# A change to a kernel

A Trainium2 kernel in raw Bass. Each change is traced through the code before it is run; then its result is given, and at the end why.

## The inputs

From the reference program:

~~~python
kernel_name = 'mk_adaln_attn_ffn_d4_seqx_r8_a2a9c1'
~~~

The reference program's inputs, by name, type and shape:

~~~text
x: float32 [4, 256, 256]
fside_BxSxS_0: float32 [4, 256, 256]
cond_512: float32 [4, 64]
L0_cond_w: float32 [256]
L0_cond_u: float32 [256]
L0_attn_w_qkv: float32 [256, 768]
L0_attn_b_qkv: float32 [768]
L0_attn_w_out: float32 [256, 256]
L0_attn_b_out: float32 [256]
L0_cond2_w: float32 [256]
L0_cond2_u: float32 [256]
L0_ffn_gate_w: float32 [16, 256]
L0_ffn_w13: float32 [16, 352, 256]
L0_ffn_w2: float32 [16, 256, 176]
L0_ffn_sw13: float32 [704, 256]
L0_ffn_sw2: float32 [256, 352]
L1_cond_w: float32 [256]
L1_cond_u: float32 [256]
L1_attn_key: float32 [2, 256, 256]
L1_attn_value: float32 [2, 256, 256]
L1_attn_Wqkv: float32 [768, 256]
L1_attn_Wproj: float32 [256, 256]
L1_attn_bproj: float32 [256]
L1_cond2_w: float32 [256]
L1_cond2_u: float32 [256]
L1_ffn_router_w: float32 [8, 256]
L1_ffn_gate_w: float32 [8, 176, 256]
L1_ffn_up_w: float32 [8, 176, 256]
L1_ffn_down_w: float32 [8, 256, 176]
L2_cond_w: float32 [256]
L2_cond_u: float32 [256]
L2_attn_A: float32 [256, 64]
L2_attn_B: float32 [256, 64]
L2_attn_C_w: float32 [256, 256]
L2_attn_C_b: float32 [256]
L2_attn_D_w: float32 [256, 256]
L2_attn_D_b: float32 [256]
L2_attn_log_delta: float32 [256]
L2_cond2_w: float32 [256]
L2_cond2_u: float32 [256]
L2_ffn_w_gate: float32 [1024, 256]
L2_ffn_w_up: float32 [1024, 256]
L2_ffn_w_down: float32 [256, 1024]
L2_ffn_ln_weight: float32 [1024]
L3_cond_w: float32 [256]
L3_cond_u: float32 [256]
L3_attn_Wq: float32 [256, 512]
L3_attn_Wk: float32 [256, 256]
L3_attn_Wv: float32 [256, 256]
L3_attn_Wo: float32 [512, 256]
L3_cond2_w: float32 [256]
L3_cond2_u: float32 [256]
L3_ffn_Wg: float32 [8, 256, 256]
L3_ffn_Wu: float32 [8, 256, 256]
L3_ffn_Wd: float32 [8, 256, 256]
L3_ffn_Ga: float32 [2, 256, 64]
L3_ffn_Gb: float32 [2, 64, 256]
L3_ffn_Ua: float32 [2, 256, 64]
L3_ffn_Ub: float32 [2, 64, 256]
L3_ffn_Da: float32 [2, 256, 64]
L3_ffn_Db: float32 [2, 64, 256]
L3_ffn_Wr: float32 [256, 8]
L3_ffn_temperature: float32 [1]
~~~

## The kernel

This version passes the check below. Parts that the changes do not touch are left out, as marked.

~~~python
from contextlib import ExitStack
import numpy as np
import concourse.bass as bass
from concourse import mybir
F32 = mybir.dt.float32
F32R = mybir.dt.float32r
BF16 = mybir.dt.bfloat16
ALU = mybir.AluOpType
ACT = mybir.ActivationFunctionType
AX = mybir.AxisListType
P = 128
B, T, C = 4, 256, 256
N = B * T
KC = C // P
HALF = N // 2
HEADS, SLOT = 16, 32
GROUPS = HEADS * SLOT // P
# ... lines 18 to 26 left out
ATTN_COLS = 2 * GROUPS * P + C
# ... lines 28 to 34 left out
def build(nc, io, out):
    ctx = ExitStack()
    with ctx:
# ... lines 38 to 41 left out
        banks = ctx.enter_context(nc.psum_tensor("bank", [P, 8, 512], F32))
        bank = [banks[:, i, :] for i in range(8)]
# ... lines 44 to 71 left out
        turn_bias = sb("turn_bias", [P, 2, GROUPS])
# ... lines 73 to 77 left out
        sum_rows = sb("sum_rows", [P, GROUPS, P])
        sum_pick = sb("sum_pick", [P, GROUPS, P])
        slot_one = sb("slot_one", [P, 1])
        v_sb = sb("v_sb", [P, 2, HEADS * SLOT])
# ... lines 82 to 109 left out
        sum_cols = sb("sum_cols", [P, GROUPS, SLOT])
        route = prob_mem[:, 0:7 * TILES * 16].rearrange("p (i c) -> p i c", i=7)
        qk = c_rows[:, :, :].rearrange("p a (b t) -> p (a b) t", t=T)
# ... lines 113 to 180 left out
        def den_dve(dve, o, e=None):
            n, b = UNITS[o]
            tok = slice(b * T, b * T + T)
# ... lines 184 to 304 left out
        def setup_pool(pool):
# ... lines 306 to 329 left out
            for g in range(GROUPS):
                pool.memset(sum_cols[:, g, g::GROUPS], 1.0).then_inc(const_p, 1)
                split = sum_rows[:, g, :].rearrange("p (j d) -> p j d", d=SLOT)
                pool.affine_select(out=split, in_=split, compare_op=ALU.not_equal, fill=1.0, base=-g,
                                   pattern=[[-SLOT, P // SLOT], [0, SLOT]], channel_multiplier=1).then_inc(const_p, 1)
                split = sum_pick[:, g, g::GROUPS].rearrange("p (j i) -> p j i", j=P // SLOT)
                pool.affine_select(out=split, in_=split, compare_op=ALU.not_equal, fill=1.0, base=-16,
                                   pattern=[[-SLOT, P // SLOT], [0, SLOT // GROUPS]], channel_multiplier=1).then_inc(const_p, 1)
# ... lines 338 to 340 left out
            for b in range(1, B):
                tok = slice(b * T, b * T + T)
# ... lines 343 to 374 left out
        def setup_act(act):
# ... lines 376 to 388 left out
            for half in range(2):
                tok = slice(half * HALF, half * HALF + HALF)
# ... lines 391 to 404 left out
        def values_act(act, b):
            tok = slice(b * T, b * T + T)
            act.activation(side[:, :, tok], side[:, :, tok], ACT.Identity, scale=gscale[:, 0, b:b + 1]).then_inc(setup_a, 1)
        def setup_dve(dve):
# ... lines 409 to 438 left out
            dve.memset(v_sb[:, :, 16::SLOT], 1.0).then_inc(slot_v, 1)
            dve.tensor_reduce(slot_one[:, :], ident[:, 16::SLOT], AX.X, ALU.add).then_inc(slot_v, 1)
# ... lines 441 to 487 left out
        n_scores = sem("n_scores")
        n_maxed = sem("n_maxed")
        n_turned = sem("n_turned")
        n_added = sem("n_added")
        n_scores_t = sem("n_scores_t")
        n_exp = sem("n_exp")
# ... lines 494 to 502 left out
        class SoftmaxAttention:
            PAIRS = (0, 2, 1, 3)
            TURN = (2, 3, 0, 1)
            BIAS = {"L0": 2 * GROUPS, "L1": 2 * GROUPS + KC}
            def __init__(self, name, gate, units, x_ready, x_value, first, causal):
                self.name, self.gate, self.units = name, gate, units
                self.x_ready, self.x_value = x_ready, x_value
                self.first, self.causal = first, causal
                self.W = 384 if causal else 512
                self.p_t = [prob_mem[:, 4 * self.W * i:4 * self.W * i + 4 * self.W].rearrange("p (j k) -> p j k", j=4) for i in range(2)]
                self.keys = ((0, 0, 0), (1, P if causal else 0, T))
                self.queries = ((0, 0, P if causal else T), (1, P if causal else T, T))
                self.maxes = act_s[:, 0, :].rearrange("p (i h c) -> p i h c", i=2, h=2)
                self.inv = act_s[:, 1, 0:T]
                self.tanh = work[:, 2:4, :] if causal else prob_mem[:, 0:2 * N].rearrange("p (k t) -> p k t", k=KC)
            def mixed(self, b):
                return attn_t if self.causal else work[:, b, :].rearrange("p (g t) -> p g t", t=T)
            def proj_pe(self, pe, b, n):
                f = self.first + b
                if n == 0:
                    pe.wait_ge(n_gated, f + 1)
                    if b:
                        pe.wait_ge(n_maxed, 8 * f)
                if n == 2 and b:
                    pe.wait_ge(n_added, 4 * f)
                if n == 2 and b == 0 and not self.causal:
                    pe.wait_ge(F0.x_done, 4)
                if n == 3:
                    pe.wait_ge(n_copied, 4 * f + 3)
                pair, to = self.PAIRS[n], (bank[0], bank[1], bank[7], bank[7])[n]
                for g in range(2):
                    for kc in range(KC):
                        mm = pe.matmul(to[:, g * T:g * T + T], w_attn[:, kc, (pair * 2 + g) * P:(pair * 2 + g + 1) * P],
                                       self.inputs(b)[:, kc, :], start=(kc == 0), stop=(kc == KC - 1))
                mm.then_inc(n_proj, 1)
            def values_pe(self, pe, b):
                pe.wait_ge(n_added, 4 * (self.first + b) + 1)
                for tt in range(2):
                    for kc in range(KC):
                        mm = pe.matmul(bank[7][:, tt * C:tt * C + C], self.inputs(b)[:, kc, tt * P:tt * P + P],
                                       w_attn[:, kc, 2 * GROUPS * P:ATTN_COLS], start=(kc == 0), stop=(kc == KC - 1))
# ... lines 544 to 550 stand in the diff
                if p:
                    pe.wait_ge(n_maxed, 8 * f + p)
# ... lines 553 to 563 stand in the diff
                if g == 0:
                    pe.wait_ge(n_copied, 4 * f + 4)
                if g == 1:
                    pe.wait_ge(n_v_ready, f + 1)
                if g == 2 and b:
                    pe.wait_ge(n_normed, 2 * f - 1)
                if g == 3 and b:
                    if self.causal:
                        pe.wait_ge(n_x_done, f)
                    else:
                        pe.wait_ge(n_normed, 2 * f)
                if g >= 2 and b == 0:
                    pe.wait_ge(n_added, 4 * f + g)
# ... lines 577 to 592 stand in the diff
                if self.causal:
                    pe.wait_ge(n_masked, 4 * f + g + 1)
                else:
                    pe.wait_ge(n_exp, 4 * f + g + 1)
                if g == 0:
                    pe.wait_ge(n_v_ready, f + 1)
                if g % 2 == 0 and 2 * f + g // 2:
                    pe.wait_ge(n_ctx, 2 * f + g // 2)
                p = self.p_t[g % 2]
                for k, q0, at in self.keys:
                    for j in range(4):
                        v0 = (4 * g + j) * SLOT
                        mm = pe.matmul(bank[6][SLOT * j:SLOT * j + SLOT, g % 2 * T + q0:g % 2 * T + T], v_sb[:, k, v0:v0 + SLOT],
                                       p[:, j, at:at + T - q0], start=(k == 0), stop=(k == 1), tile_position=(0, SLOT * j))
                mm.then_inc(n_mixed, 1)
            def sums_pe(self, pe, b):
                f = self.first + b
                pe.wait_ge(n_ctx, 2 * f + 2)
                pe.wait_ge(n_added, 4 * f + 6 if b + 1 < B else 4 * f + 4)
                for g in range(GROUPS):
                    mm = pe.matmul(bank[7][:, 0:T], sum_pick[:, g, :], self.mixed(b)[:, g, :], start=(g == 0), stop=(g == GROUPS - 1))
                mm.then_inc(n_sums, 1)
            def spread_bank(self, b, half):
                return bank[6] if half and b + 1 == B else bank[7]
            def spread_pe(self, pe, b, half):
                f = self.first + b
                pe.wait_ge(n_inv, f + 1)
                if half and b + 1 < B:
                    pe.wait_ge(n_added, 4 * f + 7)
                for g in range(2):
                    mm = pe.matmul(self.spread_bank(b, half)[:, g * T:g * T + T], sum_rows[:, 2 * half + g, :], self.inv, start=True, stop=True)
                mm.then_inc(n_spread, 1)
            def out_at(self, b, m):
                return bank[7][:, m * T:m * T + T]
            def out_pe(self, pe, b):
# ... lines 628 to 630 left out
                for m in range(KC):
                    for ch in range(GROUPS):
                        mm = pe.matmul(self.out_at(b, m), w_out[:, ch, m * P:m * P + P], attn_t[:, ch, :],
                                       start=(ch == 0), stop=(ch == GROUPS - 1))
                mm.then_inc(n_out, 1)
            def tanh_act(self, act):
                if not self.causal:
                    for half in range(2):
                        act.wait_ge(self.x_ready, self.x_value + 2 * half)
                        tok = slice(half * HALF, half * HALF + HALF)
                        act.activation(self.tanh[:, :, tok], x[:, :, tok], ACT.Tanh, scale=0.5).then_inc(n_tanh, 1)
                    act.preload_act_table_set("natural_log_exp_and_others")
            def inputs(self, b):
                return hb if self.causal else G[:, G_SLOT[self.gate], :, b * T:b * T + T]
            def heads_act(self, act, b, n):
                if self.causal:
                    return
                f, pair = self.first + b, self.PAIRS[n]
                act.wait_ge(n_proj, 4 * f + n + 1)
                if n < 2 and b:
                    act.wait_ge(n_scores_t, 4 * f - 2)
                if n >= 2 and b:
                    act.wait_ge(n_scores_t, 4 * f)
                src, dst = (bank[0], bank[1], bank[7], bank[7])[n], qk[:, pair * 2:pair * 2 + 2, :]
# ... lines 655 to 659 left out
            def exp_act(self, act, b, g):
                i = 4 * (self.first + b) + g
                act.wait_ge(n_scores_t, i + 1)
                if i >= 2:
                    act.wait_ge(n_mixed, i - 1)
                act.activation(self.p_t[g % 2], banks[:, 2:6, 0:self.W], ACT.Exp).then_inc(n_exp, 1)
            def ctx_act(self, act, b, half):
                f = self.first + b
                act.wait_ge(n_mixed, 4 * f + 2 * half + 2)
                if half == 0 and b and self.causal:
# ... lines 670 to 691 left out
            def gate_dve(self, dve, b):
                g = G[:, G_SLOT[self.gate], :, b * T:b * T + T]
                dve.wait_ge(n_tanh, self.first // 2 + b // 2 + 1)
                dve.wait_ge(g_done, UNITS.index((self.gate, b)) + 1)
                if self.causal and b:
                    dve.wait_ge(n_vproj, b)
                dve.scalar_tensor_tensor(out=hb[:, :, :] if self.causal else g, in0=self.tanh[:, :, b * T:b * T + T], scalar=1.0,
                                         in1=g, op0=ALU.add, op1=ALU.mult).then_inc(n_gated, 1)
            def values_dve(self, dve, b):
                f = self.first + b
                dve.wait_ge(n_vproj, f + 1)
                if f:
                    dve.wait_ge(n_mixed, 4 * f)
                dst = v_sb[:, :, :].rearrange("p t (h s) -> p t h s", s=SLOT)[:, :, :, 0:16]
                src = bank[7].rearrange("p (t h e) -> p t h e", t=2, e=16)
                if self.causal:
                    for tt in range(2):
                        v = dve.tensor_tensor(dst[:, tt], src[:, tt], bias_v[:, :].rearrange("p (h e) -> p h e", e=16), ALU.add)
                else:
                    for tt in range(2):
                        v = dve.tensor_copy(dst[:, tt], src[:, tt])
                v.then_inc(n_v_ready, 1)
            def rope_dve(self, dve, b, n):
                if not self.causal:
# ... lines 716 to 718 left out
                if b:
                    dve.wait_ge(n_scores_t, 4 * b - 2 if n < 2 else 4 * b)
                src = (bank[0], bank[1], bank[7], bank[7])[n]
                for g in range(2):
                    r = dve.scalar_tensor_tensor(out=qk[:, 2 * pair + g, :], in0=src[:, g * T:g * T + T],
# ... lines 724 to 726 left out
            def turn_weights_pool(self, pool):
                pool.wait_ge(attn_w["L0"], 16)
                w = [w_attn[:, kc, 0:2 * GROUPS * P].rearrange("p (h s) -> p h s", s=SLOT) for kc in range(KC)]
# ... lines 730 to 738 left out
            def tables_dve(self, dve):
# ... lines 740 to 744 left out
                rows = ([0] * 21 + [16] * 8 + [0] * 3, [0] * 17 + [21] * 4 + [0] * 4 + [21] * 4 + [0] * 3)
                sines = work[:, 1, 0:2 * T].rearrange("p (i t) -> p i t", i=2)
                dve.wait_ge(slot_v, 3)
                dve.stream_shuffle(turn_rows[:, 0:1], slot_one[:, :], rows[0]).then_inc(n_tab, 1)
                for i in range(2):
                    dve.stream_shuffle(turn_bias[:, i, :], bias_attn[:, i * GROUPS:i * GROUPS + GROUPS], bias[i]).then_inc(n_tab, 1)
# ... lines 751 to 753 left out
                dve.stream_shuffle(turn_rows[:, 1:2], turn_rows[:, 0:1], rows[1]).then_inc(n_tab, 1)
# ... lines 755 to 761 left out
            def max_dve(self, dve, b, p):
                f, g = self.first + b, p // 2
                dve.wait_ge(n_scores, 8 * f + p + 1)
# ... lines 765 to 767 left out
                to = self.maxes[:, g % 2, :, SLOT * j + 16:SLOT * j + 64:SLOT]
                if self.causal:
                    for q, at, keys in self.queries:
                        r = dve.tensor_reduce(to[:, q, :], banks[:, 0:2, at:at + keys], AX.X, ALU.max, negate=True)
# ... lines 772 to 775 left out
            def add_dve(self, dve, b, g):
                dve.wait_ge(n_turned, 4 * (self.first + b) + g + 1)
                q = qk[:, g, :]
                dve.tensor_tensor(q, bank[7][:, 0:T], q, ALU.add).then_inc(n_added, 1)
            def inv_dve(self, dve, b):
                dve.wait_ge(n_sums, self.first + b + 1)
                dve.reciprocal(self.inv, bank[7][:, 0:T]).then_inc(n_inv, 1)
            def norm_dve(self, dve, b, half):
                dve.wait_ge(n_spread, 2 * (self.first + b) + half + 1)
                m = self.mixed(b)[:, 2 * half:2 * half + 2, :]
                dve.tensor_tensor(m, self.spread_bank(b, half).rearrange("p (g t) -> p g t", g=2), m, ALU.mult).then_inc(n_normed, 1)
            def tail_dve(self, dve, b):
                dve.wait_ge(n_out, self.first + b + 1)
# ... lines 789 to 793 left out
            def mask_pool(self, pool, b, g):
                if not self.causal:
                    return
                pool.wait_ge(n_exp, 4 * b + g + 1)
# ... lines 798 to 802 left out
            def pool(self, pool):
                if not self.causal:
                    pool.wait_ge(self.x_ready, self.x_value)
                    pool.memset(act_s[:, 0, :], 0.0).then_inc(n_zeroed, 1)
                for b in range(B):
                    if b:
                        self.mask_pool(pool, b - 1, 3)
                    self.mask_pool(pool, b, 0)
                    self.sum_pool(pool, b, 0)
                    self.mask_pool(pool, b, 1)
                    self.mask_pool(pool, b, 2)
                    self.sum_pool(pool, b, 1)
                    if not self.causal and b == B - 2:
                        for p in (0, 1):
                            F1.gu_pool(pool, p)
                            F1.d_pool(pool, p)
                self.mask_pool(pool, B - 1, 3)
            def sum_pool(self, pool, b, i):
                if i < len(self.units[b]):
                    sum_pool(pool, self.units[b][i])
        class CausalAttention(SoftmaxAttention):
            def pe(self, pe):
                pe.wait_ge(attn_w[self.name], 16)
                pe.wait_ge(const_p, CONSTS)
                pe.wait_ge(w_turned, 12)
                pe.wait_ge(n_zeroed, 1)
                self.proj_pe(pe, 0, 0)
                self.proj_pe(pe, 0, 1)
# ... lines 831 to 869 stand in the diff
                self.mix_pe(pe, B - 1, 3)
                self.sums_pe(pe, B - 1)
                F0.gate_pe(pe, 0, 0)
                self.spread_pe(pe, B - 1, 0)
                F0.up_pe(pe, 0, 0)
                self.spread_pe(pe, B - 1, 1)
                F0.logits_pe(pe, 0)
                self.out_pe(pe, B - 1)
            def act(self, act):
                act.wait_ge(misc_in, 16 * 3)
                self.tanh_act(act)
                for b in range(B):
                    self.units_exp_act(act, b, 0)
                    if b:
                        self.exp_act(act, b - 1, 3)
                    self.scale_act(act, b, 0, 0)
                    self.scale_act(act, b, 0, 1)
                    if b:
                        self.ctx_act(act, b - 1, 1)
                    self.exp_act(act, b, 0)
                    if b == 0:
                        act.wait_ge(n_gated, self.first + 1)
# ... lines 892 to 895 left out
                    self.scale_act(act, b, 1, 1)
                    self.ctx_act(act, b, 0)
                    self.units_exp_act(act, b, 1)
                    self.inv_act(act, b, 1)
                self.exp_act(act, B - 1, 3)
                F0.tanh_act(act, 0)
                self.ctx_act(act, B - 1, 1)
            def dve(self, dve):
                dve.wait_ge(misc_in, 16 * 3)
                dve.wait_ge(n_zeroed, 1)
                self.gate_dve(dve, 0)
                keys_dve(dve)
                self.tables_dve(dve)
                dve.wait_ge(n_tab, 11)
                self.rope_dve(dve, 0, 0)
                self.rope_dve(dve, 0, 1)
                for b in range(B):
                    self.max_dve(dve, b, 0)
                    self.rope_dve(dve, b, 2)
                    self.scan_dve(dve, b, 0, False, 0)
                    self.max_dve(dve, b, 1)
                    self.scan_dve(dve, b, 0, False, 1)
                    self.rope_dve(dve, b, 3)
                    self.max_dve(dve, b, 2)
                    self.add_dve(dve, b, 0)
                    self.scan_dve(dve, b, 0, True, 0)
                    self.max_dve(dve, b, 3)
                    self.scan_dve(dve, b, 0, True, 1)
                    self.values_dve(dve, b)
                    self.max_dve(dve, b, 4)
                    self.add_dve(dve, b, 1)
                    self.den_dve(dve, b, 0)
                    if b:
                        self.inv_dve(dve, b - 1)
                    self.max_dve(dve, b, 5)
                    if b:
                        self.norm_dve(dve, b - 1, 0)
                    self.made_dve(dve, b, 0)
                    self.max_dve(dve, b, 6)
                    self.add_dve(dve, b, 2)
                    self.scan_dve(dve, b, 1, False, 0)
                    if b:
                        self.norm_dve(dve, b - 1, 1)
                    self.scan_dve(dve, b, 1, False, 1)
                    self.max_dve(dve, b, 7)
                    if b + 1 < B:
                        self.gate_dve(dve, b + 1)
                    if b:
                        self.tail_dve(dve, b - 1)
                    self.scan_dve(dve, b, 1, True, 0)
                    self.add_dve(dve, b, 3)
                    self.scan_dve(dve, b, 1, True, 1)
                    self.den_dve(dve, b, 1)
                    if b + 1 < B:
                        self.rope_dve(dve, b + 1, 0)
                        self.rope_dve(dve, b + 1, 1)
                    self.made_dve(dve, b, 1)
                F0.gate_h_dve(dve, 0)
                F0.low_h_dve(dve, 0)
                self.inv_dve(dve, B - 1)
                self.norm_dve(dve, B - 1, 0)
                self.norm_dve(dve, B - 1, 1)
                self.tail_dve(dve, B - 1)
        class OpenAttention(SoftmaxAttention):
            def pe(self, pe):
                pe.wait_ge(attn_w[self.name], 32)
                pe.wait_ge(n_zeroed, 2)
                self.proj_pe(pe, 0, 0)
                self.proj_pe(pe, 0, 1)
# ... lines 965 to 1001 stand in the diff
                self.mix_pe(pe, B - 1, 2)
                self.mix_pe(pe, B - 1, 3)
                self.sums_pe(pe, B - 1)
                self.out_pe(pe, 1, range(B - 1))
                self.spread_pe(pe, B - 1, 0)
                self.spread_pe(pe, B - 1, 1)
                self.out_pe(pe, 0, (B - 1,))
                self.out_pe(pe, 1, (B - 1,))
                self.out_pe(pe, 2, range(B))
                self.out_pe(pe, 3, range(B))
            def out_at(self, tb, m):
                return bank[2 * tb + m][:, 0:T] if tb < 2 else bank[2 * tb + 1][:, m * T:m * T + T]
            def out_pe(self, pe, tb, sources):
                if sources[0] == 0 and tb == 0:
                    pe.wait_ge(n_maxed, 8 * (self.first + B))
                if sources[-1] == B - 1:
                    pe.wait_ge(n_normed, 2 * (self.first + B) - 1 + tb // 2)
                else:
                    pe.wait_ge(n_normed, 2 * (self.first + B) - 2)
                for m in range(KC):
# ... lines 1022 to 1026 left out
            def act(self, act):
# ... lines 1028 to 1030 left out
                for b in range(B):
# ... lines 1032 to 1040 left out
                    if b == 0:
                        act.wait_ge(n_gated, self.first + B)
# ... lines 1043 to 1047 left out
                    self.ctx_act(act, b, 0)
                    self.scale_act(act, b, 1, 1)
                    self.units_exp_act(act, b, 1)
                    if b + 1 < B:
                        self.heads_act(act, b + 1, 0)
                        self.heads_act(act, b + 1, 1)
                    if b + 1 == B:
                        self.exp_act(act, b, 3)
                    self.inv_act(act, b, 1)
                    if b == B - 2:
                        for p in (0, 1):
                            F1.split_gu_act(act, p)
                            F1.split_d_act(act, p)
                self.ctx_act(act, B - 1, 1)
                F1.tanh_act(act, 0)
            def dve(self, dve):
                dve.wait_ge(n_zeroed, 2)
                for b in range(B):
                    self.max_dve(dve, b, 0)
                    self.scan_dve(dve, b, 0, False, 0)
                    if b == 0:
                        self.gate_dve(dve, 1)
                    self.max_dve(dve, b, 1)
                    self.scan_dve(dve, b, 0, False, 1)
                    self.max_dve(dve, b, 2)
                    self.scan_dve(dve, b, 0, True, 0)
                    self.add_dve(dve, b, 0)
                    self.max_dve(dve, b, 3)
                    self.scan_dve(dve, b, 0, True, 1)
                    if b == 0:
                        self.gate_dve(dve, 2)
                        self.gate_dve(dve, 3)
                    self.values_dve(dve, b)
                    self.add_dve(dve, b, 1)
                    self.max_dve(dve, b, 4)
                    self.den_dve(dve, b, 0)
                    if b:
                        self.inv_dve(dve, b - 1)
                    self.max_dve(dve, b, 5)
                    self.made_dve(dve, b, 0)
                    if b:
                        self.norm_dve(dve, b - 1, 0)
                    self.max_dve(dve, b, 6)
                    self.add_dve(dve, b, 2)
                    self.scan_dve(dve, b, 1, False, 0)
                    if b:
                        self.norm_dve(dve, b - 1, 1)
                    self.max_dve(dve, b, 7)
                    self.scan_dve(dve, b, 1, False, 1)
                    self.add_dve(dve, b, 3)
                    self.scan_dve(dve, b, 1, True, 0)
                    self.scan_dve(dve, b, 1, True, 1)
                    self.den_dve(dve, b, 1)
                    self.made_dve(dve, b, 1)
                self.inv_dve(dve, B - 1)
                self.norm_dve(dve, B - 1, 0)
                self.norm_dve(dve, B - 1, 1)
                self.tail_dve(dve, 0)
                self.tail_dve(dve, 1)
                F1.gate_h_dve(dve, 0)
                self.tail_dve(dve, 2)
                F1.low_h_dve(dve, 0)
                self.tail_dve(dve, 3)
        ROPE32 = list(range(16, 32)) + list(range(16))
        c_tanh = sem("c_tanh")
        c_gated = sem("c_gated")
        c_vproj = sem("c_vproj")
# ... lines 1115 to 1129 left out
        class CappedAttention:
            PAIRS = (0, 2, 1, 3)
            WIDE = 384
            def __init__(self, gate, made, x_ready, x_value):
                self.gate, self.made = gate, made
                self.x_ready, self.x_value = x_ready, x_value
                self.qk = (qk, h.rearrange("p k (a t) -> p (k a) t", t=T))
# ... lines 1137 to 1140 left out
            def values_pe(self, pe, b):
# ... lines 1142 to 1146 left out
                for tt in range(2):
                    for kc in range(KC):
                        mm = pe.matmul(bank[4][:, tt * C:tt * C + C], hb[:, kc, tt * P:tt * P + P],
                                       w_attn[:, kc, 2 * GROUPS * P:ATTN_COLS], start=(kc == 0), stop=(kc == KC - 1))
# ... lines 1151 to 1168 left out
            def at(self, n):
                return slice(4, 6) if n == 0 else slice(2 * n - 2, 2 * n)
            def scores_pe(self, pe, b, g):
                if g in (0, 2):
                    pe.wait_ge(c_rope, 12 * b + (8 if g == 0 else 12))
                if 4 * b + g:
                    pe.wait_ge(c_cap, 4 * b + g)
                m = self.qk[b % 2]
                for k, q0, at in self.KEYS:
                    for j in range(4):
                        rows = slice(SLOT * j, SLOT * j + SLOT)
                        mm = pe.matmul(bank[j][:, at:at + T - q0], m[rows, GROUPS + g // 2, k * P:k * P + P], m[rows, g, q0:T],
                                       start=True, stop=True, tile_position=(SLOT * j, 0))
                mm.then_inc(c_scores, 1)
            def mix_pe(self, pe, b, g):
                i = 4 * b + g
                pe.wait_ge(c_masked, i + 1)
                if i:
                    pe.wait_ge(c_ctx, i)
                if g == 0:
                    pe.wait_ge(c_v_ready, b + 1)
                    if b:
                        pe.wait_ge(c_inv, b)
                p = self.p_t[i % 2]
                for k, q0, at in self.KEYS:
                    for j in range(4):
                        rows, v0 = slice(SLOT * j, SLOT * j + SLOT), b % 2 * C + (4 * (g // 2) + j) * SLOT
                        pe.matmul(bank[6][rows, q0:T], v_sb[:, k, v0:v0 + SLOT], p[:, j, at:at + T - q0],
                                  start=(k == 0), stop=(k == 1), tile_position=(0, SLOT * j))
                for k, q0, at in self.KEYS:
                    for j in range(4):
                        rows = slice(SLOT * j, SLOT * j + SLOT)
                        mm = pe.matmul(bank[7][rows, q0:T], sum_cols[:, g, :], p[:, j, at:at + T - q0],
                                       start=(g == 0 and k == 0), stop=(g == 3 and k == 1), tile_position=(0, SLOT * j))
                mm.then_inc(c_mixed, 1)
            def spread_pe(self, pe, b):
                pe.wait_ge(c_inv, b + 1)
                if b < B - 1:
                    pe.wait_ge(c_copied, 3 * (b + 1) + 3)
                else:
                    pe.wait_ge(c_x_done, b)
                for half in range(2):
                    for g in range(2):
                        mm = pe.matmul(bank[4 + half][:, g * T:g * T + T], sum_rows[:, 2 * half + g, :], self.SUM_INV,
                                       start=True, stop=True)
                    mm.then_inc(c_spread, 1)
            def out_pe(self, pe, b):
# ... lines 1216 to 1218 left out
                for m in range(KC):
                    for ch in range(GROUPS):
                        mm = pe.matmul(bank[4][:, m * T:m * T + T], w_out[:, ch, m * P:m * P + P], self.mixed[b % 2][:, ch, :],
                                       start=(ch == 0), stop=(ch == GROUPS - 1))
                mm.then_inc(c_out, 1)
            def pe(self, pe):
# ... lines 1225 to 1228 left out
                for b in range(B):
                    self.scores_pe(pe, b, 0)
                    if b:
                        self.mix_pe(pe, b - 1, 3)
                    self.scores_pe(pe, b, 1)
                    if b:
                        self.spread_pe(pe, b - 1)
# ... lines 1236 to 1240 left out
                    self.mix_pe(pe, b, 0)
                    self.scores_pe(pe, b, 2)
                    if b + 1 < B:
                        self.heads_pe(pe, b + 1, 1)
                    self.mix_pe(pe, b, 1)
                    self.scores_pe(pe, b, 3)
                    if b + 1 < B:
                        self.heads_pe(pe, b + 1, 2)
                    self.mix_pe(pe, b, 2)
                self.mix_pe(pe, B - 1, 3)
                self.spread_pe(pe, B - 1)
# ... lines 1252 to 1258 left out
            def heads_act(self, act, b, n):
# ... lines 1260 to 1263 left out
                act.activation(self.qk[b % 2][:, self.at(n), :], src.rearrange("p (g t) -> p g t", g=2), ACT.Copy)\
# ... lines 1265 to 1318 left out
            def values_dve(self, dve, b):
                dve.wait_ge(c_vproj, b + 1)
                if b >= 2:
                    dve.wait_ge(c_mixed, 4 * (b - 1))
                dve.tensor_copy(v_sb[:, :, b % 2 * C:b % 2 * C + C], bank[4].rearrange("p (t c) -> p t c", t=2)).then_inc(c_v_ready, 1)
            def rope_dve(self, dve, b, n):
                at = 12 * b + 4 * n
                dst = self.qk[b % 2][:, self.at(n), :]
# ... lines 1327 to 1351 left out
            def dve(self, dve):
                self.gate_dve(dve, 0)
                self.values_dve(dve, 0)
                for n in range(3):
                    self.rope_dve(dve, 0, n)
                for b in range(B):
# ... lines 1358 to 1364 left out
                    if b + 1 < B:
                        self.values_dve(dve, b + 1)
# ... lines 1367 to 1384 left out
            def pool(self, pool):
                for b in range(B):
                    for g in range(GROUPS):
# ... lines 1388 to 1424 left out
        class Experts:
            PERIOD = 10
            def __init__(self, name, gate, order, plain, experts, rows, units, unit_from, x_ready, x_value, route_at, sources, before, k):
                self.before = before
                self.name, self.gate, self.order, self.plain, self.E, self.rows = name, gate, order, plain, experts, rows
# ... lines 1430 to 1444 left out
                first = c_rows[:, 0, :].rearrange("p (k t) -> p k t", k=KC) if name == "L3" else h[:, :, 0:HALF]
                self.h = (first, h[:, :, HALF:N])
# ... lines 1447 to 1450 left out
            def pieces(self, p):
                r0 = self.order[p] * P
                return [(max(e * self.rows, r0) - r0, min((e + 1) * self.rows, r0 + P) - r0, e)
                        for e in range(self.E) if e * self.rows < r0 + P and (e + 1) * self.rows > r0]
# ... lines 1455 to 1517 left out
            def rows_pe(self, pe, p, half, n):
                tok = slice(half * HALF, half * HALF + HALF)
                for kc in range(KC):
                    w = slice((2 * n + kc) * P, (2 * n + kc) * P + P)
# ... lines 1522 to 1527 left out
            def down_pe(self, pe, p, half):
# ... lines 1529 to 1536 left out
                for m in range(KC):
                    w = slice(m * P, m * P + P)
# ... lines 1539 to 1553 left out
            def turn_pe(self, pe):
                L, E = self, self.E
                if L.plain:
                    pe.wait_ge(L.act_lo, L.count(1, 0))
                pe.wait_ge(L.r_step, L.route_steps)
                for half in range(2):
                    for tt in range(4):
                        mm = pe.transpose(bank[L.turn_banks[half]][0:E, tt * P:tt * P + P],
                                          route[:, 0, (half * 4 + tt) * E:(half * 4 + tt + 1) * E], ident[:, :])
                    mm.then_inc(L.c_turned, 1)
# ... lines 1564 to 1572 left out
            def pe(self, pe):
# ... lines 1574 to 1582 left out
                if L.plain:
# ... lines 1584 to 1587 left out
                    L.turn_pe(pe)
# ... lines 1589 to 1593 left out
                else:
                    if L.name == "L1":
                        L.turn_pe(pe)
                    L.gate_up_pe(pe, 1, 0)
                    L.gate_up_pe(pe, 1, 1)
                    if L.name == "L3":
                        L.turn_pe(pe)
# ... lines 1601 to 1817 left out
            def low_h_dve(self, dve, half):
                L, tok = self, slice(half * HALF, half * HALF + HALF)
# ... lines 1820 to 1995 left out
        C_B, D_B, LOG_DELTA, DECAY, AB = (slice(KC * i, KC * i + KC) for i in range(5))
        def mixer_pe(pe):
            pe.wait_ge(cd_w, 16)
            for half in range(2):
                tok = slice(half * HALF, half * HALF + HALF)
                pe.wait_ge(mixer_gated, half + 1)
                for m in range(KC):
                    for col, first in ((C, 4), (0, 0)):
                        if half == 0 and m and first == 0:
                            pe.wait_ge(lora_add, 10)
                        for kc in range(KC):
                            mm = pe.matmul(bank[first + 2 * m + half][:, :], w_attn[:, kc, col + m * P:col + m * P + P],
                                           h[:, kc, tok], start=(kc == 0), stop=(kc == KC - 1))
                        mm.then_inc(mixer_mm, 1)
        def mixer_act(act):
            act.wait_ge(rest_in, 16 * 4)
            for half in range(2):
                tok = slice(half * HALF, half * HALF + HALF)
# ... lines 2014 to 2026 left out
        def mixer_gate_dve(dve, half):
            tok = slice(half * HALF, half * HALF + HALF)
# ... lines 2029 to 2031 left out
        def mixer_dve(dve):
# ... lines 2033 to 2036 left out
            for half in range(2):
                tok = slice(half * HALF, half * HALF + HALF)
# ... lines 2039 to 2084 left out
        def bit_tanh_act(act, half):
            tok = slice(half * HALF, half * HALF + HALF)
            act.wait_ge(mixer_x, 2 * half + 2)
            act.activation(h[:, :, tok], x[:, :, tok], ACT.Tanh, scale=0.5).then_inc(bit_tanh, 1)
        def bit_gate_dve(dve, half):
            tok = slice(half * HALF, half * HALF + HALF)
# ... lines 2091 to 2207 left out
        def scales_pool(pool, half):
            at = slice(4 * half, 4 * half + 4)
# ... lines 2210 to 2237 left out
        def bit_dve(dve):
            def scales(half):
                at, base = slice(4 * half, 4 * half + 4), BIT_STEPS[half]
# ... lines 2241 to 2345 left out
        def _(sp):
# ... lines 2347 to 2363 left out
            for g in range(6):
                at, odd = (g // 2 * C, g % 2) if g < 4 else (g * C - 2 * C, 0)
                for kc in range(KC):
                    sp.dma_start(w_attn[:, kc, g * P:g * P + P].rearrange("p (j e) -> p j e", e=SLOT),
                                 io["L3_w_attn"][:, kc, at:at + C].rearrange("p (j r e) -> p r j e", r=2, e=SLOT)[:, odd])\
                      .then_inc(attn_w["L3"], 16)
            sp.dma_start(w_attn[:, :, 4 * C:5 * C], io["L3_w_attn"][:, :, 4 * C:5 * C]).then_inc(attn_w["L3"], 16)
            for g in range(GROUPS):
                for j in range(4):
                    to, at = SLOT * j, SLOT * (2 * (j % 2) + g % 2)
                    sp.dma_start(w_out[to:to + SLOT, g, :], io["L3_w_out"][at:at + SLOT, g // 2 * 2 + j // 2, :])\
# ... lines 2375 to 2431 left out
def padded_heads(w):
    full = np.zeros((w.shape[0], HEADS, SLOT), w.dtype)
    full[:, :, :w.shape[2]] = w
    return full.reshape(w.shape[0], HEADS * SLOT)
def expert_chunks(gate, up, down):
    rows = gate.shape[0]
    chunks = -(-rows // P)
    out = np.zeros((chunks + 1, P, 768), gate.dtype)
    for n, w in enumerate((gate, up)):
        full = np.zeros((chunks * P, C), w.dtype)
        full[:rows] = w
        out[:chunks, :, n * 256:n * 256 + 256] = full.reshape(chunks, P, KC, P).transpose(0, 3, 2, 1).reshape(chunks, P, 256)
    full = np.zeros((chunks * P, C), down.dtype)
    full[:rows] = down
    out[:chunks, :, 512:] = full.reshape(chunks, P, C)
    return out
def rope_tables():
    tab = np.zeros((SLOT, 4, T), np.float32)
    tab[:, 0] = 1.0
    for first, dims in ((0, 4), (2, 32)):
# ... lines 2452 to 2454 left out
        tab[0:half, first], tab[half:dims, first] = np.cos(angle), np.cos(angle)
        tab[0:half, first + 1], tab[half:dims, first + 1] = -np.sin(angle), np.sin(angle)
    return np.tile(tab, (P // SLOT, 1, 1))
def kernel(**inputs):
# ... lines 2459 to 2480 left out
    arrays["attn_bias"] = np.concatenate(
        [padded_heads(b0[:, :, 0]).reshape(GROUPS, P).T, padded_heads(b0[:, :, 1]).reshape(GROUPS, P).T,
# ... lines 2483 to 2520 left out
~~~

## The check

Each version is built for the chip and then run in the instruction-level simulator with its race detector on. The run must end, and the outputs must be finite and agree with the reference within bounds. A version can fail by a data race, a semaphore race, a deadlock, NaN or inf, wrong values, a read of memory that it has not written, or a refusal by the build. The simulator fills memory that was never written with NaN and refuses most reads of bytes that still belong to an earlier tile. The race detector takes semaphore waits and drains, with what follows from them, as order. Queue order serves between TensorE's matmuls and transposes, except in the row-tile case below; on another engine it does not order a compute instruction's write after an earlier compute instruction's read, whatever the distance. It also counts as data races, when nothing orders them, two engines on one PSUM bank and 32-partition quadrant, reads included; two matmuls from different row tiles of one tiling mode into one bank and quadrant; and two Pool instructions in which different Q7 cores both read or both write the same 16 partitions, the cores being counted from each operand's start partition. A wait on an engine's compute instruction covers its earlier compute instructions. Most reads of SBUF or PSUM bytes last written under another tensor's name are refused, padding included.

## Change 1, to the kernel above

~~~diff
--- before.py
+++ after.py
@@ -544,7 +544,7 @@
                 mm.then_inc(n_vproj, 1)
             def heads(self, p):
                 return ((i, (2 * p + i) // 4, slice(SLOT * ((2 * p + i) % 4), SLOT * ((2 * p + i) % 4) + SLOT)) for i in range(2))
-            def scores_pe(self, pe, b, p):
+            def scores_wait(self, pe, b, p):
                 f = self.first + b
                 if p in (0, 4):
                     pe.wait_ge(n_copied, 4 * f + p // 2 + 2)
@@ -553,11 +553,26 @@
                 if self.causal:
                     for i in range(2):
                         pe.matmul(bank[i][:, 0:384], ident_bf[:, :], negmask[:, :], start=True, stop=False)
-                for q, at, keys in self.queries:
-                    for i, g, rows in self.heads(p):
-                        mm = pe.matmul(bank[i][:, at:at + keys], qk[rows, g, q * P:q * P + P], qk[rows, GROUPS + g, 0:keys],
-                                       start=not self.causal, stop=q == 1 or not self.causal, tile_position=(rows.start, 0))
+            def scores_part(self, pe, p, part):
+                q, at, keys = self.queries[part]
+                for i, g, rows in self.heads(p):
+                    mm = pe.matmul(bank[i][:, at:at + keys], qk[rows, g, q * P:q * P + P], qk[rows, GROUPS + g, 0:keys],
+                                   start=not self.causal, stop=q == 1 or not self.causal, tile_position=(rows.start, 0))
+                return mm
+            def scores_pe(self, pe, b, p):
+                self.scores_wait(pe, b, p)
+                for part in range(2):
+                    mm = self.scores_part(pe, p, part)
                 mm.then_inc(n_scores, 1)
+            def both_pe(self, pe, b, p):
+                self.scores_t_wait(pe, b, p // 2 - 1, p % 2 == 0)
+                self.scores_wait(pe, b, p)
+                for part in range(2):
+                    mm = self.scores_part(pe, p, part)
+                    mt = self.scores_t_part(pe, p // 2 - 1, part, (0, 1) if p % 2 else (2, 3))
+                mm.then_inc(n_scores, 1)
+                if p % 2:
+                    mt.then_inc(n_scores_t, 1)
             def turn_pe(self, pe, b, g):
                 f = self.first + b
                 pe.wait_ge(n_maxed, 8 * f + 2 * g + 2)
@@ -577,16 +592,23 @@
                 for q in range(2):
                     mm = pe.transpose(bank[7][:, q * P:q * P + P], self.maxes[:, g % 2, q, :], ident[:, :])
                 mm.then_inc(n_turned, 1)
+            def scores_t_wait(self, pe, b, g, first):
+                i = 4 * (self.first + b) + g
+                if first:
+                    pe.wait_ge(n_added, i + 1)
+                    if i:
+                        pe.wait_ge(n_exp, i)
+            def scores_t_part(self, pe, g, part, heads):
+                k, q0, at = self.keys[part]
+                for j in heads:
+                    rows = slice(SLOT * j, SLOT * j + SLOT)
+                    mm = pe.matmul(bank[2 + j][:, at:at + T - q0], qk[rows, GROUPS + g, k * P:k * P + P],
+                                   qk[rows, g, q0:T], start=True, stop=True, tile_position=(SLOT * j, 0))
+                return mm
             def scores_t_pe(self, pe, b, g):
-                i = 4 * (self.first + b) + g
-                pe.wait_ge(n_added, i + 1)
-                if i:
-                    pe.wait_ge(n_exp, i)
-                for k, q0, at in self.keys:
-                    for j in range(4):
-                        rows = slice(SLOT * j, SLOT * j + SLOT)
-                        mm = pe.matmul(bank[2 + j][:, at:at + T - q0], qk[rows, GROUPS + g, k * P:k * P + P],
-                                       qk[rows, g, q0:T], start=True, stop=True, tile_position=(SLOT * j, 0))
+                self.scores_t_wait(pe, b, g, True)
+                for part in range(2):
+                    mm = self.scores_t_part(pe, g, part, range(4))
                 mm.then_inc(n_scores_t, 1)
             def mix_pe(self, pe, b, g):
                 f = self.first + b
@@ -831,39 +853,38 @@
                 for b in range(B):
                     if b:
                         self.scores_t_pe(pe, b - 1, 3)
+                    if b:
                         self.mix_pe(pe, b - 1, 2)
                     self.scores_pe(pe, b, 0)
                     self.proj_pe(pe, b, 2)
                     self.scores_pe(pe, b, 1)
                     self.proj_pe(pe, b, 3)
-                    self.scores_pe(pe, b, 2)
                     if b:
                         self.mix_pe(pe, b - 1, 3)
                     self.turn_pe(pe, b, 0)
-                    self.scores_pe(pe, b, 3)
                     self.values_pe(pe, b)
-                    self.scores_pe(pe, b, 4)
+                    self.both_pe(pe, b, 2)
+                    if b:
+                        self.sums_pe(pe, b - 1)
+                    self.both_pe(pe, b, 3)
                     self.turn_pe(pe, b, 1)
-                    self.scores_t_pe(pe, b, 0)
-                    if b:
-                        self.sums_pe(pe, b - 1)
-                    self.scores_pe(pe, b, 5)
                     if b:
                         self.spread_pe(pe, b - 1, 0)
-                    self.scores_pe(pe, b, 6)
-                    self.scores_t_pe(pe, b, 1)
+                    self.mix_pe(pe, b, 0)
+                    self.both_pe(pe, b, 4)
+                    if b:
+                        self.spread_pe(pe, b - 1, 1)
+                    self.both_pe(pe, b, 5)
                     self.turn_pe(pe, b, 2)
-                    self.mix_pe(pe, b, 0)
-                    if b:
-                        self.spread_pe(pe, b - 1, 1)
-                    self.scores_pe(pe, b, 7)
-                    self.scores_t_pe(pe, b, 2)
                     if b:
                         self.out_pe(pe, b - 1)
                     self.mix_pe(pe, b, 1)
+                    self.both_pe(pe, b, 6)
+                    self.both_pe(pe, b, 7)
                     self.turn_pe(pe, b, 3)
                     if b + 1 < B:
                         self.proj_pe(pe, b + 1, 0)
+                    if b + 1 < B:
                         self.proj_pe(pe, b + 1, 1)
                 self.scores_t_pe(pe, B - 1, 3)
                 self.mix_pe(pe, B - 1, 2)
@@ -965,37 +986,36 @@
                 for b in range(B):
                     if b:
                         self.scores_t_pe(pe, b - 1, 3)
+                    if b:
                         self.mix_pe(pe, b - 1, 2)
                     self.proj_pe(pe, b, 2)
                     self.scores_pe(pe, b, 0)
                     self.proj_pe(pe, b, 3)
                     self.scores_pe(pe, b, 1)
-                    self.scores_pe(pe, b, 2)
                     if b:
                         self.mix_pe(pe, b - 1, 3)
                     self.turn_pe(pe, b, 0)
-                    self.scores_pe(pe, b, 3)
                     self.values_pe(pe, b)
-                    self.scores_pe(pe, b, 4)
+                    self.both_pe(pe, b, 2)
+                    if b:
+                        self.sums_pe(pe, b - 1)
+                    self.both_pe(pe, b, 3)
                     self.turn_pe(pe, b, 1)
-                    self.scores_t_pe(pe, b, 0)
-                    if b:
-                        self.sums_pe(pe, b - 1)
-                    self.scores_pe(pe, b, 5)
-                    self.scores_t_pe(pe, b, 1)
-                    self.scores_pe(pe, b, 6)
                     if b:
                         self.spread_pe(pe, b - 1, 0)
                     self.mix_pe(pe, b, 0)
+                    self.both_pe(pe, b, 4)
+                    if b:
+                        self.spread_pe(pe, b - 1, 1)
+                    self.both_pe(pe, b, 5)
                     self.turn_pe(pe, b, 2)
-                    if b:
-                        self.spread_pe(pe, b - 1, 1)
-                    self.scores_pe(pe, b, 7)
-                    self.scores_t_pe(pe, b, 2)
+                    self.mix_pe(pe, b, 1)
+                    self.both_pe(pe, b, 6)
+                    self.both_pe(pe, b, 7)
                     self.turn_pe(pe, b, 3)
-                    self.mix_pe(pe, b, 1)
                     if b + 1 < B:
                         self.proj_pe(pe, b + 1, 0)
+                    if b + 1 < B:
                         self.proj_pe(pe, b + 1, 1)
                 self.scores_t_pe(pe, B - 1, 3)
                 self.out_pe(pe, 0, range(B - 1))
~~~

### Trace

1. The diff, hunk by hunk.
 - Hunk at 544: `scores_pe` is split into `scores_wait` and `scores_part`. A new `both_pe(b, p)` interleaves score matmuls (banks 0, 1) with transposed-score matmuls of group p//2-1 (banks 2 to 5). Semaphores: n_copied, n_maxed, n_scores, n_scores_t.
 - Hunk at 577: `scores_t_pe` is split into `scores_t_wait` (n_added, n_exp) and `scores_t_part` (banks 2+j).
 - Hunk at 831: the TensorE order of `CausalAttention.pe` changes. `scores_pe` 2 to 7 become `both_pe` 2 to 7, `scores_t_pe` 0 to 2 are absorbed, and mix, sums, spread and out calls move.
 - Hunk at 965: the same for `OpenAttention.pe`.
 - No hunk touches the `act`, `dve` or `pool` lists, nor `max_dve` or `add_dve`.

2. Does the split itself keep the old meaning? `scores_pe` still waits, then runs both parts and increments n_scores on the last score matmul. The old loop `for q, at, keys in self.queries` equals `part` 0 and 1. `scores_t_pe` calls the wait with `True`, then both parts with `range(4)`, and increments n_scores_t once. Calls left in the old form are equivalent.

3. Row tiles inside `both_pe`. For p=2, `heads(2)` gives heads 4 and 5: g=1, rows 0:32 and 32:64, into banks 0 and 1. The transposed part uses heads (2, 3), rows 64:96 and 96:128, into banks 4 and 5. For p=3 the scores use rows 64:128 into banks 0 and 1, and the transposed part uses heads (0, 1) into banks 2 and 3. Bank 2+j only ever receives row tile j from these calls, and the two streams share no bank in one call. Could p=3 meet p=2 in bank 0 from another row tile? `pe.wait_ge(n_maxed, 8 * f + p)` requires the max of p=2, which waited for the scores of p=2, so those are apart. No bank conflict comes out of the interleaving.

4. The increments. In `both_pe` n_scores is attached to the last score matmul, with the last transposed matmuls issued after it. A wait on an instruction covers the earlier ones, so the readers of banks 0 and 1 are served. n_scores_t is raised only at odd p on `mt`, after heads (2, 3) of the preceding even call. One increment per group remains: groups 0, 1, 2 at p = 3, 5, 7 and group 3 through `scores_t_pe`. Both counters rise from TensorE alone, in order; the counts per sample, 8 and 4, match the consumers.

5. Moved waits: the first trip of `CausalAttention`, b=0, f=0. TensorE now issues `scores_pe(0)`, `proj_pe(2)`, `scores_pe(1)`, `proj_pe(3)`, `turn_pe(0)`, `values_pe`, then `both_pe(2)`. The early part: n_scores reaches 1 and then 2. `turn_pe(0, 0)` waits `n_maxed, 8 * f + 2 * g + 2`, that is 2, and n_copied 4. VectorE supplies these: `max_dve(0)`, `rope_dve(2)`, `max_dve(1)` and `rope_dve(3)` are listed in that order, with scans between. So the turn runs and n_turned can become 1.

6. Next on TensorE is `values_pe(pe, 0)`, whose first line is `pe.wait_ge(n_added, 4 * (self.first + b) + 1)`, so n_added must be 1. Who raises it? Among the printed lines only `add_dve`, with `.then_inc(n_added, 1)`. The VectorE list after `rope_dve(b, 3)` reads:
 `self.max_dve(dve, b, 2)`
 `self.add_dve(dve, b, 0)`
 So `max_dve(0, 2)` stands before the first add in one in-order queue.

7. What does `max_dve(0, 2)` need? `dve.wait_ge(n_scores, 8 * f + p + 1)` gives n_scores >= 3. The third increment of n_scores belongs to the scores of p=2. Before the change `scores_pe(pe, b, 2)` stood ahead of `turn_pe(b, 0)`, which met that wait. Now p=2 is scored only in `both_pe(pe, b, 2)`, behind `values_pe` in the TensorE queue. At that point n_scores is 2.

8. The cycle: TensorE waits in `values_pe` for n_added = 1. The add is queued on VectorE behind `max_dve(0, 2)`, which waits for n_scores = 3. That increment comes from TensorE behind `values_pe`. Is there an escape through reordering? The Trainium skill gives VectorE's queue as strict FIFO. TensorE may only pull weight loads ahead, while its matmuls keep program order. A blocked wait therefore holds everything after it on either engine.

9. Would the cycle vanish if `values_pe` did not stand there? `both_pe(2)` itself begins with `self.scores_t_wait(pe, b, 0, True)`, which waits `n_added, i + 1` = 1 before it scores p=2. The same two engines block each other there. Nor could another engine raise n_added or n_scores on the printed lines: n_scores comes only from `scores_pe` and `both_pe`, n_added only from `add_dve`.

10. A middle trip has the same shape. `both_pe(4)` waits n_added 4f+2, but causal VectorE runs `max_dve(b, 4)`, needing n_scores 8f+5, before `add_dve(b, 1)`. Likewise `both_pe(6)` waits n_added 4f+3, while `max_dve(b, 6)` precedes `add_dve(b, 2)`. Only the tail call, `scores_t_pe(b, 3)`, follows every max of its sample: `max_dve(b, 7)` waits n_scores 8f+8, raised by `both_pe(7)`, and `add_dve(b, 3)` comes after it.

11. `OpenAttention`: VectorE runs `max_dve(b, 2)`, a scan, then `add_dve(b, 0)`. TensorE runs `turn_pe(b, 0)`, `values_pe`, `both_pe(2)`. The same cycle stands there with f = 4 on (if `first` is 4): n_added 17 against n_scores 35. Group 1 differs, since `add_dve(b, 1)` precedes `max_dve(b, 4)` there. It is not reached.

12. Other moved calls, briefly. `mix_pe(b, 0)` now stands before `both_pe(4)`; it needs n_exp or n_masked of group 0, which n_scores_t from p=3 would feed. `sums_pe(b-1)` between p=2 and p=3 waits `n_added, 4 * f + 6` with f of the previous sample, that is group 1 of the present sample, whose add in the causal list follows `max_dve(b, 3)`, which needs scores p=3 issued after the sums. That is a further blockage for b >= 1, later than the first.

13. Weighing: the interleaving of tiles and banks is sound, but the VectorE lists still put max 2 ahead of add 0, while TensorE now demands add 0 before it makes scores 2. This binds on every schedule in the first sample of the first attention, before any output. The forecast is a deadlock, with TensorE in `values_pe` at n_added 1 and VectorE in `max_dve` at n_scores 3.

Verdict before the run: it deadlocks (chance of passing: 2 in 100).

### Result

The version deadlocked.

~~~text
DeadlockException: Deadlock detected!
simulate(): machine quiescent with 43 timeline(s) still parked — deadlock:
  core 0 I-2305: parked on SemWait { wait: SyncWait { sync_type: semaphore, id: 146, ant_name: Some("n_scores"), wait_mode: sem_ge_imm, wait_value: Some(3), wait_reg: None }, receive_overhead_ns: 7 }
  core 0 I-462: parked on SemWait { wait: SyncWait { sync_type: semaphore, id: 150, ant_name: Some("n_scores_t"), wait_mode: sem_ge_imm, wait_value: Some(1), wait_reg: None }, receive_overhead_ns: 8 }
  core 0 I-4909: parked on SemWait { wait: SyncWait { sync_type: semaphore, id: 149, ant_name: Some("n_added"), wait_mode: sem_ge_imm, wait_value: Some(1), wait_reg: None }, receive_overhead_ns: 29 }
[cut]
~~~

## Trying a fix

Steps 5 to 8 found it: I-2305 is parked on n_scores 3 and I-4909 on n_added 1; I-462 on n_scores_t 1 follows. The message is cut. The repair supplies adds before maxima, here and in step 10's pairs, and restores bank 7's order: sums after turn 1, spread 1 after turn 2.

~~~diff
--- before.py
+++ after.py
@@ -865,17 +865,15 @@
                     self.values_pe(pe, b)
                     self.both_pe(pe, b, 2)
-                    if b:
-                        self.sums_pe(pe, b - 1)
                     self.both_pe(pe, b, 3)
                     self.turn_pe(pe, b, 1)
                     if b:
+                        self.sums_pe(pe, b - 1)
                         self.spread_pe(pe, b - 1, 0)
                     self.mix_pe(pe, b, 0)
                     self.both_pe(pe, b, 4)
-                    if b:
-                        self.spread_pe(pe, b - 1, 1)
                     self.both_pe(pe, b, 5)
                     self.turn_pe(pe, b, 2)
                     if b:
+                        self.spread_pe(pe, b - 1, 1)
                         self.out_pe(pe, b - 1)
                     self.mix_pe(pe, b, 1)
@@ -938,24 +936,24 @@
                     self.scan_dve(dve, b, 0, False, 1)
                     self.rope_dve(dve, b, 3)
+                    self.add_dve(dve, b, 0)
                     self.max_dve(dve, b, 2)
-                    self.add_dve(dve, b, 0)
                     self.scan_dve(dve, b, 0, True, 0)
                     self.max_dve(dve, b, 3)
                     self.scan_dve(dve, b, 0, True, 1)
                     self.values_dve(dve, b)
-                    self.max_dve(dve, b, 4)
                     self.add_dve(dve, b, 1)
                     self.den_dve(dve, b, 0)
                     if b:
                         self.inv_dve(dve, b - 1)
+                    self.max_dve(dve, b, 4)
                     self.max_dve(dve, b, 5)
                     if b:
                         self.norm_dve(dve, b - 1, 0)
                     self.made_dve(dve, b, 0)
+                    self.add_dve(dve, b, 2)
+                    if b:
+                        self.norm_dve(dve, b - 1, 1)
                     self.max_dve(dve, b, 6)
-                    self.add_dve(dve, b, 2)
                     self.scan_dve(dve, b, 1, False, 0)
-                    if b:
-                        self.norm_dve(dve, b - 1, 1)
                     self.scan_dve(dve, b, 1, False, 1)
                     self.max_dve(dve, b, 7)
@@ -998,16 +996,15 @@
                     self.values_pe(pe, b)
                     self.both_pe(pe, b, 2)
-                    if b:
-                        self.sums_pe(pe, b - 1)
                     self.both_pe(pe, b, 3)
                     self.turn_pe(pe, b, 1)
                     if b:
+                        self.sums_pe(pe, b - 1)
                         self.spread_pe(pe, b - 1, 0)
                     self.mix_pe(pe, b, 0)
                     self.both_pe(pe, b, 4)
-                    if b:
-                        self.spread_pe(pe, b - 1, 1)
                     self.both_pe(pe, b, 5)
                     self.turn_pe(pe, b, 2)
+                    if b:
+                        self.spread_pe(pe, b - 1, 1)
                     self.mix_pe(pe, b, 1)
                     self.both_pe(pe, b, 6)
@@ -1090,7 +1087,7 @@
                     self.max_dve(dve, b, 1)
                     self.scan_dve(dve, b, 0, False, 1)
-                    self.max_dve(dve, b, 2)
                     self.scan_dve(dve, b, 0, True, 0)
                     self.add_dve(dve, b, 0)
+                    self.max_dve(dve, b, 2)
                     self.max_dve(dve, b, 3)
                     self.scan_dve(dve, b, 0, True, 1)
@@ -1100,17 +1097,17 @@
                     self.values_dve(dve, b)
                     self.add_dve(dve, b, 1)
+                    self.den_dve(dve, b, 0)
+                    if b:
+                        self.inv_dve(dve, b - 1)
                     self.max_dve(dve, b, 4)
-                    self.den_dve(dve, b, 0)
-                    if b:
-                        self.inv_dve(dve, b - 1)
                     self.max_dve(dve, b, 5)
                     self.made_dve(dve, b, 0)
                     if b:
                         self.norm_dve(dve, b - 1, 0)
+                    self.add_dve(dve, b, 2)
+                    if b:
+                        self.norm_dve(dve, b - 1, 1)
                     self.max_dve(dve, b, 6)
-                    self.add_dve(dve, b, 2)
                     self.scan_dve(dve, b, 1, False, 0)
-                    if b:
-                        self.norm_dve(dve, b - 1, 1)
                     self.max_dve(dve, b, 7)
                     self.scan_dve(dve, b, 1, False, 1)
~~~

Each add now precedes the maximum whose scores wait for it; `inv_dve` precedes maximum 4 and the second norm precedes maximum 6. Bank 7 keeps its former sequence in both classes, so its reuse waits still count rightly. The main risk is the left-out part of the `act` lists: `both_pe` 6 now needs `exp_act` of group 1 before maximum 6, which could form a cycle with the later scans. Left-out buffer guards are a smaller risk. Chance of passing: 73 in 100.

The patched version passed the check.

The run confirms the new orders and their left-out guards in the simulator; the patched version was not run on a chip. The patch cures the cycle and keeps `both_pe`. It gives up `sums_pe` and the second spread between paired calls. Moving norm 1 is a guess at causal `out_pe`'s left-out wait; in `OpenAttention` no printed wait needs it. No run tested one hunk alone, and no other printed place needs mending.

## Why change 1 failed

The rule is that a wait must not stand, in its engine's in-order list, ahead of work that its own producer needs, whether the producer waits for that work itself or is queued behind an instruction that does. It comes from the code's waits plus the Trainium skill: VectorE's queue is strict FIFO and TensorE's matmuls keep program order. A chip would hang too, though that was not run.

Before the change, `scores_pe(pe, b, 2)` did not wait on `n_added` and stood ahead of `turn_pe` and `values_pe`, so the maximum could run first.

The trace in hindsight. The forecast was right. Steps 6 to 8 decided it and hold. Step 5's claim that VectorE supplies n_copied and n_maxed rests partly on left-out increments; step 11 assumes `first` is 4. Step 11 also leaves out group 2 of `OpenAttention`, where `max_dve(b, 6)` precedes `add_dve(b, 2)` as in the causal list; the patch swaps that pair too. The later blocks of steps 10 to 12 were not reached. The patched version has none of them: it moves the adds and puts `sums_pe` after `turn_pe(pe, b, 1)`.

Step 12 omits at least two more for b >= 1. The failing orders have `spread_pe(pe, b - 1, 0)` before `both_pe(pe, b, 4)`, yet it waits `n_inv`, whose printed source `inv_dve(b - 1)` is queued behind `max_dve(b, 4)`, which needs the scores of that call. They also have `spread_pe(pe, b - 1, 1)` before `turn_pe(pe, b, 2)`, yet it waits `n_added` for group 2 of the present sample. The patched version leaves the first spread in place and moves `inv_dve` ahead of that maximum; it moves the second spread behind that turn.

In the causal class `out_pe(pe, b - 1)` before `both_pe(pe, b, 6)` is likely a third, since its left-out wait would need the norm queued behind `max_dve(b, 6)`. The passing run also agrees with step 3 on the banks, in the simulator only.

To carry over. When two matmul streams with separate waits are merged into one call, check each merged wait against the other engine's in-order list: the producer of that semaphore must not be queued behind a consumer of what the merged call has yet to issue. Do the same for every call moved across a producer, such as the sums and spreads here.
